# A change to a kernel

A Trainium2 kernel in raw Bass. Each change is traced through the code before it is run; then its result is given, and at the end why.

## The inputs

The reference program's inputs, by name, type and shape:

~~~text
x: float32 [64, 64, 256]
ctx_2048: float32 [64, 64, 256]
itok_BxS_0_1023: int32 [64, 64]
mask_BxS2_bk0: bool [64, 64]
L0_ffn_gate_w: float32 [32, 256]
L0_ffn_gate_bias: float32 [32]
L0_ffn_w1: float32 [32, 256, 128]
L0_ffn_w2: float32 [32, 128, 256]
L0_ffn_w3: float32 [32, 256, 128]
L0_ffn_shared_gate: float32 [256, 256]
L0_ffn_shared_up: float32 [256, 256]
L0_ffn_shared_down: float32 [256, 256]
L1_xattn_Wh: float32 [2, 128, 128]
L1_xattn_wg_w: float32 [256, 256]
L1_xattn_wo_w: float32 [256, 256]
L1_xattn_gn_gamma: float32 [256]
L1_xattn_gn_beta: float32 [256]
L1_ffn_in_gamma: float32 [256]
L1_ffn_in_beta: float32 [256]
L1_ffn_agg_w: float32 [256, 256]
L1_ffn_agg_b: float32 [256]
L1_ffn_pn_gamma: float32 [256]
L1_ffn_pn_beta: float32 [256]
L1_ffn_d1_w: float32 [256, 1024]
L1_ffn_d1_b: float32 [1024]
L1_ffn_d2_w: float32 [1024, 256]
L1_ffn_d2_b: float32 [256]
L1_ffn_bc_w: float32 [256, 256]
L1_ffn_bc_b: float32 [256]
L1_ffn_gate_w: float32 [256, 256]
L1_ffn_gate_b: float32 [256]
L1_ffn_out_gamma: float32 [256]
L1_ffn_out_beta: float32 [256]
L2_xattn_W_kvc: float32 [256, 64]
L2_xattn_W_dq: float32 [256, 96]
L2_xattn_W_uq: float32 [96, 2048]
L2_xattn_W_qr: float32 [96, 1024]
L2_xattn_W_uk: float32 [64, 2048]
L2_xattn_W_kr: float32 [64, 64]
L2_xattn_W_uv: float32 [64, 2048]
L2_xattn_W_o: float32 [2048, 256]
L2_ffn_w1: float32 [704, 256]
L2_ffn_w2: float32 [704, 256]
L2_ffn_w3: float32 [256, 704]
L3_xattn_gamma: float32 []
L3_ffn_gate_w: float32 [8, 256]
L3_ffn_w1: float32 [8, 256, 176]
L3_ffn_w2: float32 [8, 176, 256]
L3_ffn_w3: float32 [8, 256, 176]
L3_ffn_sw1: float32 [256, 176]
L3_ffn_sw2: float32 [176, 256]
L3_ffn_sw3: float32 [256, 176]
~~~

## The kernel

This version passes the check below. Parts that the changes do not touch are left out, as marked.

~~~python
from contextlib import ExitStack
import numpy as np
import concourse.bass as bass
from concourse import mybir
ALU = mybir.AluOpType
ACT = mybir.ActivationFunctionType
AX = mybir.AxisListType
F32 = mybir.dt.float32
BF16 = mybir.dt.bfloat16
# ... lines 10 to 15 stand in the diff
NT = N // P
DK = D // P
LN_EPS = 1e-5
NEG = -1e30
E0, TOP0, G0, TG0, F0, FS0, SCALE0 = 32, 4, 4, 2, 128, 256, 2.0
CAP0 = 2 * (256 * TOP0 // E0)
NX = N + CAP0
# ... lines 23 to 27 left out
HID2, EPS2 = 704, 1e-8
FT2 = -(-HID2 // P)
# ... lines 30 to 36 left out
LANES = 2
CREDIT = LANES
WIDE = 4
def ready(t, lanes=LANES):
    return t + 1 + lanes
def freed(t):
    return t + 1
# ... lines 44 to 58 left out
CONSTS = {}
_at = 0
for _name, _width in (("ident", 128), ("cos", 128), ("sin", 128), ("before", 128), ("iota", 64),
# ... lines 62 to 65 left out
def constants():
    c = np.zeros((P, CONST_W), np.float32)
    def put(name, v, rows=slice(0, P)):
# ... lines 69 to 75 left out
    put("cos", np.concatenate([cos, cos]), slice(64, 128))
    put("sin", np.concatenate([sin, -sin]), slice(64, 128))
    i = np.arange(P)
    put("before", (i[:, None] < i[None, :]).astype(np.float32))
# ... lines 80 to 84 left out
    put("decay", dm.transpose(1, 0, 2).reshape(S, H1 * S), slice(0, S))
# ... lines 86 to 89 left out
    low = (np.arange(G0)[None, :] < np.arange(G0)[:, None]).astype(np.float32)
    put("lower", low.reshape(1, 16))
# ... lines 92 to 96 left out
def open_sems(nc, ctx, names):
    OPENED.append(names)
    got = {n: nc.alloc_semaphore(f"{n}_{len(OPENED)}") for n in names.split()}
    HELD.extend(got.values())
    return got
def recycle(nc):
    nc.clear_and_free_semaphores(list(HELD))
    HELD.clear()
    nc.all_engine_barrier()
def give_credit(pool, sems, names, step=1):
    for n in names.split():
        pool.sem_inc(sems[n], CREDIT * step)
def half(ap):
# ... lines 110 to 115 stand in the diff
def newton_rstd(nc, c, link, src, mean, rstd, cols, eps):
    v = nc.vector
    m_even, m_odd = src[:, cols, 1], src[:, cols, 4]
    v_even, v_odd = src[:, cols, 2], src[:, cols, 5]
    mean, y = mean[:, cols], rstd[:, cols]
    row = lambda n: c.small[:, n, cols]
    v.tensor_tensor(mean, m_even, m_odd, ALU.add)
    v.tensor_tensor(row(0), m_even, m_odd, ALU.subtract)
# ... lines 124 to 131 left out
    for _ in range(3):
# ... lines 133 to 135 left out
EARLY, LATE4 = slice(0, NT - 4), slice(NT - 4, NT)
def finish_stats(nc, c, ch, cols, shift=None):
# ... lines 138 to 141 left out
def normalize(nc, c, out, t):
    return nc.vector.tensor_scalar(out, at_tile(c.x, t), c.mean[:, bass.ds(t, 1)], c.rstd[:, bass.ds(t, 1)],
                                   ALU.subtract, ALU.mult)
def transpose_tile(nc, c, bank, src):
    for k in range(DK):
        last = nc.tensor.transpose(bank[:, k * P:(k + 1) * P], src[:, k * P:(k + 1) * P], c.ident)
    return last
class Carve:
    def __init__(self, space):
        self.space, self.at = space, 0
    def take(self, rows, a, b):
        part = self.space[0:rows, self.at:self.at + a * b]
        self.at += a * b
        return part.rearrange("p (a b) -> p a b", a=a)
def stage_l0_attention(nc, c):
    with ExitStack() as ctx:
        sb = lambda n, sh, dt=F32: ctx.enter_context(nc.sbuf_tensor(n, sh, dt))
        CTX, LEAD, KR, R, CH = 10, 3, 6, 3, 4
# ... lines 160 to 164 left out
        xn = sb("xn_a", [P, R, D]); xT = sb("xT_a", [P, R, DK, P])
# ... lines 166 to 173 left out
        s = open_sems(nc, ctx, "stat_chain half_set consts_loaded a_weights a_masks a_pre a_gram a_wk a_prob_zero a_chain a_split "
                      "xn_ready feat_ready feat_copied v_ready v_copied keys_ready key_copied rot_ready keys_done "
                      "scores_ready soft_ready prob_ready probT_ready probT_copied read_ready x_done k_low_ready zero_set zeroed f_weights "
                      + " ".join(ctx_loaded + k_stored + x_loaded))
        block = ctx.enter_context(nc.Block())
        feat = c.bank[0][:, 0:D]
# ... lines 180 to 192 left out
        def _(sp):
# ... lines 194 to 198 left out
            def load_x(n):
                rows = slice(PER * n, PER * n + PER)
# ... lines 201 to 207 left out
            for dst, src in ((wh[:, :, :], c.d["wh"].rearrange("h d e -> d h e")),
# ... lines 209 to 211 left out
                sp.dma_start(dst, src).then_inc(s["a_weights"], 16)
# ... lines 213 to 221 left out
            for dst, src in c.first_weights:
                sp.dma_start(dst, src).then_inc(s["f_weights"], 16)
# ... lines 224 to 241 left out
        def _(pool):
            def split(t):
                parts, rest, src = k_parts[:, t % KR, :, :], k_rest[:, t % KR, :], ctx_in[:, t % CTX, :]
                pool.wait_ge(s[ctx_loaded[t % CTX]], 32 * (t // CTX) + 32)
                wait(pool, k_stored[t % KR], 48 * (t // KR))
                nc.gpsimd.tensor_copy(parts[:, 0, :], upper(src))
                nc.gpsimd.tensor_tensor(rest, src, upper(src), ALU.subtract).then_inc(s["a_split"], 1)
                pool.wait_ge(s["a_split"], t + 1)
                nc.gpsimd.tensor_copy(parts[:, 1, :], upper(rest))
                nc.gpsimd.tensor_tensor(parts[:, 2, :], rest, upper(rest), ALU.subtract).then_inc(s["k_low_ready"], 1)
# ... lines 252 to 263 left out
        def _(pe):
            def features(t):
                pe.wait_ge(s["xn_ready"], t + 1)
                wait(pe, "feat_copied", t)
                transpose_tile(nc, c, feat, xn[:, t % R, :]).then_inc(s["feat_ready"], 1)
# ... lines 269 to 287 left out
            def scores(t):
                pe.wait_ge(s["feat_copied"], t + 1)
                wait(pe, "x_done", t - 2)
                for b in range(2):
                    q = slice(64 * b, 64 * b + 64)
                    for k in range(DK):
                        last = nc.tensor.matmul(att(t)[q, 0:S], xT[:, t % R, k, q], ctxT[:, t % CTX, k, q],
# ... lines 295 to 315 left out
        def _(act):
# ... lines 317 to 320 left out
            def feat_copy(t):
                act.wait_ge(s["feat_ready"], t + 1)
                wait(act, "scores_ready", t + 1 - R)
                act.copy(xT[:, t % R, :, :].rearrange("p k n -> p (k n)"), feat).then_inc(s["feat_copied"], 1)
# ... lines 325 to 333 left out
            def exponent(t):
                act.wait_ge(s["soft_ready"], t + 1)
                wait(act, "probT_ready", t + 1 - R)
                for b in range(2):
                    q = slice(64 * b, 64 * b + 64)
# ... lines 339 to 348 left out
        def _(dve):
# ... lines 350 to 356 left out
            def norm(t):
# ... lines 358 to 364 left out
                wait(dve, "feat_ready", t + 1 - R)
                normalize(nc, c, xn[:, t % R, :], t).then_inc(s["xn_ready"], 1)
# ... lines 367 to 410 left out
def stage_l0_ffn(nc, c):
    with ExitStack() as ctx:
        sb = lambda n, sh, dt=F32: ctx.enter_context(nc.sbuf_tensor(n, sh, dt))
        NE, LATE, R, GROUP, HALF = NT * E0, NT // 2, 3, 4, NT // 2 * E0
# ... lines 415 to 418 left out
        xn = sb("xn_b", [P, R, D]); xT = sb("xT_b", [P, LATE, D]); sig = sb("sig_b", [P, 2, D]); hT = sb("hT_b", [P, 2, D])
# ... lines 420 to 442 left out
        feat = lambda t: c.bank[2 + t % 2][:, 0:D]
# ... lines 444 to 474 left out
        def _(pe):
# ... lines 476 to 478 left out
                transpose_tile(nc, c, feat(t), xn[:, t % R, :]).then_inc(s["feat_ready"], 1)
# ... lines 480 to 486 left out
            def hidden(t):
# ... lines 488 to 501 left out
            def clear(bank, n, stop):
                return nc.tensor.matmul(bank[:, 0:n], zeros_b[:, 0:P], zeros_b[:, 0:n], start=not stop, stop=stop,
                                        skip_group_check=True)
# ... lines 505 to 596 left out
        def _(dve):
# ... lines 598 to 612 left out
                v.tensor_tensor(hT[:, t % 2, :], hid(t)[:, D:2 * D], sig[:, t % 2, :], ALU.mult).then_inc(s["hT_ready"], 1)
            def add(t):
                dve.wait_ge(s["down_ready"], t + 1)
                v.tensor_tensor(c.x[:, t, :], down(t), c.x[:, t, :], ALU.add).then_inc(s["x_done"], 1)
# ... lines 617 to 662 left out
            def choose(q):
# ... lines 664 to 668 left out
                some = slice(tiles.start, tiles.stop)
# ... lines 670 to 749 left out
def stage_l0_experts(nc, c):
    with ExitStack() as ctx:
        sb = lambda n, sh, dt=F32: ctx.enter_context(nc.sbuf_tensor(n, sh, dt))
        W, XG, XT, Y = 4, 6, 3, 4
# ... lines 754 to 756 left out
        sig = sb("sig_e", [P, 2, F0]); hid = sb("hid_e", [P, 2, F0]); hT = sb("hT_e", [P, 2, P]); y = sb("y_e", [P, Y, D])
# ... lines 758 to 763 left out
        turned = lambda g: c.bank[2 + g % 2][:, 0:P]
        feat = lambda g: c.bank[4 + g % 2][:, 0:D]
# ... lines 766 to 805 left out
        def _(pe):
# ... lines 807 to 809 left out
                transpose_tile(nc, c, feat(g), xg[:, g % XG, 0:D]).then_inc(s["feat_ready"], 1)
            def hidden(g):
# ... lines 812 to 814 left out
                for k in range(DK):
                    for a in range(2):
                        last = nc.tensor.matmul(gates(g)[half_of(a), 0:2 * F0],
                                                xT[:, g % XT, k * P + CAP0 * a:k * P + CAP0 * a + CAP0],
                                                w13[:, g % W, a, k, :], start=(k == 0), stop=(k == DK - 1),
                                                skip_group_check=True)
# ... lines 821 to 824 left out
                nc.tensor.transpose(turned(g), hid[:, g % 2, :], c.ident).then_inc(s["turned_ready"], 1)
# ... lines 826 to 853 left out
            def copy(g):
                act.wait_ge(s["turned_ready"], g + 1)
                wait(act, "down_ready", g - 1)
                act.copy(hT[:, g % 2, :], turned(g)).then_inc(s["hT_ready"], 1)
# ... lines 858 to 889 left out
def stage_l1_scores(nc, c):
    with ExitStack() as ctx:
        sb = lambda n, sh, dt=F32: ctx.enter_context(nc.sbuf_tensor(n, sh, dt))
# ... lines 893 to 904 left out
        def feat(j): return c.bank[j][:, 0:D]
        def gate(j): return c.bank[j][:, D:2 * D]
        GR = NT // WIDE
        PIECES = [(0, 1), (1, 2), (2, WIDE)] + [(WIDE * g, WIDE * g + WIDE) for g in range(1, GR)]
        FINE = 2
        some = lambda u: slice(*PIECES[u])
# ... lines 911 to 962 left out
        def _(pe):
# ... lines 964 to 970 left out
                    transpose_tile(nc, c, feat(j), xn[:, j, :]).then_inc(s["feat_ready"], 1)
# ... lines 972 to 988 left out
            nc.tensor.matmul(total, zeros[:, 0:S], zeros[:, :], start=False, stop=True,
                             skip_group_check=True).then_inc(s["sum_done"], 1)
# ... lines 991 to 1011 left out
        def _(dve):
# ... lines 1013 to 1025 left out
            def quantize(n):
                src = raw12[:, n, :] if n < 2 else raw3[:, :, :].rearrange("p a b -> p (a b)")
                dst = c.w12[:, n, :] if n < 2 else c.w3[:, :, :].rearrange("p a b -> p (a b)")
                low = below[:, 0:DK * HID2 if n < 2 else FT2 * D]
# ... lines 1030 to 1074 left out
def stage_l1_mix(nc, c):
    with ExitStack() as ctx:
        sb = lambda n, sh, dt=F32: ctx.enter_context(nc.sbuf_tensor(n, sh, dt))
# ... lines 1078 to 1086 left out
        cols = lambda p: slice(2 * p, 2 * p + 2)
        mixed = lambda p: c.bank[p % 3]
        turned = lambda p: c.bank[3 + p % 2]
# ... lines 1090 to 1189 left out
                v.tensor_tensor(both, out(p)[:, :], both, ALU.add).then_inc(s["x_done"], 1)
# ... lines 1191 to 1204 left out
def stage_l1_think(nc, c):
    with ExitStack() as ctx:
        sb = lambda n, sh, dt=F32: ctx.enter_context(nc.sbuf_tensor(n, sh, dt))
        M = B
        FT = HID1 // P
        XT, TH, GR = 5, 2, NT // WIDE
# ... lines 1211 to 1222 left out
        xn = sb("xn_g", [P, NT, D]); gate = sb("gate_g", [P, NT, D]); xT = sb("xT_g", [P, XT, D])
# ... lines 1224 to 1236 left out
        feat = lambda t: c.bank[4 + t % 2][:, 0:D]
        lin = lambda t: c.bank[6 + t % 2][:, 0:D]
        SUMS = (6, 7, 0, 1)
        both = lambda p: c.bank[SUMS[p % 4]][:, :]
# ... lines 1241 to 1332 left out
                transpose_tile(nc, c, feat(t), xn[:, t, :]).then_inc(s["feat_ready"], 1)
# ... lines 1334 to 1407 left out
        def _(act):
# ... lines 1409 to 1426 left out
            for g in range(GR):
                act.wait_ge(s["biased_ready"], WIDE * g + WIDE)
                some = gate[:, WIDE * g:WIDE * g + WIDE, :]
# ... lines 1430 to 1553 left out
def stage_l2_attention(nc, c):
    with ExitStack() as ctx:
        sb = lambda n, sh, dt=F32: ctx.enter_context(nc.sbuf_tensor(n, sh, dt))
        HP = H2 // 2
        wdq, wq, wvo = c.wdq, c.wq, c.wvo
        xn = sb("xn_l", [P, LANES, D]); xT = sb("xT_l", [P, LANES, D]); qcT = sb("qcT", [QC, LANES, P])
# ... lines 1560 to 1564 left out
        s = open_sems(nc, ctx, "stat_chain stats_done l_zero xn_ready feat_ready feat_copied qc_ready qc_copied q_ready "
# ... lines 1566 to 1569 left out
        def halves(t, n):
            return 2 * t + n + 1 + 2 * CREDIT
# ... lines 1572 to 1577 left out
        feat = lambda j: bank(j, 3)[:, 0:D]
        down = lambda j: bank(j, 3)[0:QC, D:D + P]
        @block.gpsimd
        def _(pool):
# ... lines 1582 to 1587 left out
            def key_copy(t, j):
                pool.wait_ge(s["rope_added"], quarters(t - 1, 3))
                pool.wait_ge(s["scores_ready"], halves(t - LANES, 1))
                nc.gpsimd.tensor_copy(key[:, j, :], c.keysT[:, bass.ds(t * P, P)]).then_inc(s["key_ready"], 1)
            def softmax(t, j):
                pool.wait_ge(s["rope_added"], quarters(t, 3))
                for n in range(2):
                    pool.wait_ge(s["max_ready"], halves(t, n))
                    nc.gpsimd.tensor_tensor(sc[:, j, heads(n), :], sc[:, j, heads(n), :],
                                            mx[:, j, heads(n)].unsqueeze(2).broadcast_to([P, HP, S]),
                                            ALU.subtract).then_inc(s["shifted_ready"], 1)
                for n in range(2):
                    pool.wait_ge(s["sum_ready"], halves(t, n))
# ... lines 1601 to 1603 left out
            def rope_add(t, j):
                pool.wait_ge(s["key_ready"], ready(t))
                pool.wait_ge(s["prob_ready"], halves(t - 1, 1))
# ... lines 1607 to 1622 left out
        def _(pe):
            def features(t, j):
                pe.wait_ge(s["xn_ready"], ready(t))
                transpose_tile(nc, c, feat(j), xn[:, j, :]).then_inc(s["feat_ready"], 1)
            def compress(t, j):
                pe.wait_ge(s["feat_copied"], ready(t))
                for k in range(DK):
                    last = nc.tensor.matmul(down(j), wdq[:, k, :], xT[:, j, k * P:(k + 1) * P],
                                            start=(k == 0), stop=(k == DK - 1))
                last.then_inc(s["qc_ready"], 1)
            def queries(t, j):
                pe.wait_ge(s["qc_copied"], ready(t))
                pe.wait_ge(s["x_done"], freed(t))
# ... lines 1636 to 1639 left out
            def turn(t, j, n):
                pe.wait_ge(s["prob_ready"], halves(t, n))
# ... lines 1642 to 1645 left out
                last.then_inc(s["turned_ready"], 1)
            def read(t, j):
                pe.wait_ge(s["kv_ready"], ready(t))
                for n in range(2):
                    pe.wait_ge(s["turned_copied"], halves(t, n))
# ... lines 1651 to 1654 left out
            def project(t, j):
                for n in range(2):
                    pe.wait_ge(s["read_copied"], halves(t, n))
# ... lines 1658 to 1661 left out
            def scores(t, j):
                pe.wait_ge(s["nope_copied"], ready(t))
                pe.wait_ge(s["key_ready"], ready(t))
                for h in range(H2):
                    if h % 4 == 0:
                        pe.wait_ge(s["rope_added"], quarters(t, h // 4))
                    for b in range(2):
                        r = slice(64 * b, 64 * b + 64)
# ... lines 1670 to 1673 left out
            def step(t, j, left=3):
# ... lines 1675 to 1679 left out
                if left > 2:
                    compress(t + 2, j)
                    pe.wait_ge(s["qc_copied"], ready(t + 2))
# ... lines 1683 to 1693 left out
            with pe.Fori(0, NT // 2 - 1) as i:
                step(2 * i, 0)
                step(2 * i + 1, 1)
            step(NT - 2, 0, 2)
            step(NT - 1, 1, 1)
        @block.scalar
        def _(act):
            def norm(t):
                if t >= NT:
                    return
                act.wait_ge(s["feat_ready"], freed(t))
                nc.scalar.activation(xn[:, t % 2, :], c.x[:, t, :], ACT.Identity, bias=c.shift[:, t:t + 1],
                                     scale=c.rstd[:, t:t + 1]).then_inc(s["xn_ready"], 1)
            def features(t):
                if t >= NT:
                    return
                act.wait_ge(s["feat_ready"], ready(t))
                act.wait_ge(s["qc_ready"], freed(t))
                act.copy(xT[:, t % 2, :], feat(t % 2)).then_inc(s["feat_copied"], 1)
            def compress(t):
                if t >= NT:
                    return
                act.wait_ge(s["qc_ready"], ready(t))
                act.wait_ge(s["q_ready"], freed(t))
                act.copy(qcT[:, t % 2, :], down(t % 2)).then_inc(s["qc_copied"], 1)
            def exponent(t, j):
                for n in range(2):
                    act.wait_ge(s["shifted_ready"], halves(t, n))
                    nc.scalar.activation(sc[:, j, heads(n), :], sc[:, j, heads(n), :], ACT.Exp).then_inc(s["exp_ready"], 1)
            def turned(t, j, n):
                act.wait_ge(s["read_ready"], halves(t - LANES, 1))
                act.wait_ge(s["turned_ready"], halves(t, n))
                act.copy(scT[:, j, four(n), :].rearrange("p h n -> p (h n)"),
                         bank(j, 2 + n)[:, :]).then_inc(s["turned_copied"], 1)
            def read(t, j):
                act.wait_ge(s["out_ready"], freed(t))
                for n in range(2):
                    act.wait_ge(s["read_ready"], halves(t, n))
                    act.copy(rd[:, j, four(n), :].rearrange("p h (b q) -> p b h q", b=2),
                             bank(j, n)[:, :].rearrange("p (b h q) -> p b h q", b=2, h=4)).then_inc(s["read_copied"], 1)
            def nope(t, j):
                if t >= NT:
                    return
                act.wait_ge(s["q_ready"], ready(t))
                act.wait_ge(s["scores_ready"], halves(t - LANES, 1))
# ... lines 1739 to 1741 left out
            def values(t, j):
                if t >= NT:
                    return
                act.wait_ge(s["read_ready"], halves(t - LANES, 1))
# ... lines 1746 to 1761 left out
            for t in range(NT):
# ... lines 1763 to 1765 left out
                turned(t, j, 0)
                compress(t + 2)
                turned(t, j, 1)
# ... lines 1769 to 1773 left out
        def _(dve):
            v = nc.vector
            def rope(t, j):
                dve.wait_ge(s["q_ready"], ready(t))
                dve.wait_ge(s["scores_ready"], halves(t - LANES, 1))
# ... lines 1779 to 1785 left out
            def maxima(t, j, n):
                ch = Chain(dve, s["masked"], 2 * t + n)
                dve.wait_ge(s["scores_ready"], halves(t, n))
                dve.wait_ge(s["turned_ready"], halves(t - LANES, n))
# ... lines 1790 to 1793 left out
            def sums(t, j, n):
                ch = Chain(dve, s["summed"], 2 * t + n)
                dve.wait_ge(s["exp_ready"], halves(t, n))
                ch.link(v.tensor_reduce(sm[:, j, heads(n)], sc[:, j, heads(n), :], AX.X, ALU.add))
                v.reciprocal(sm[:, j, heads(n)], sm[:, j, heads(n)]).then_inc(s["sum_ready"], 1)
            def back(t, j):
                dve.wait_ge(s["out_ready"], ready(t))
                v.tensor_tensor(at_tile(c.x, t), bank(j, 2)[:, 0:D], at_tile(c.x, t), ALU.add).then_inc(s["x_done"], 1)
            def stats(t):
                dve.wait_ge(s["x_done"], ready(t))
                v.bn_stats(at_tile(c.bn, t), at_tile(c.x, t))
            def step(t, j):
# ... lines 1806 to 1817 left out
            sch = Chain(dve, s["stat_chain"])
# ... lines 1819 to 1824 left out
            with dve.Fori(0, NT // 2 - 1) as i:
                step(2 * i + 1, 1)
                step(2 * i + 2, 0)
            softened(NT - 1, 1)
            dve.wait_ge(s["sum_ready"], halves(NT - 1, 1))
            finish_stats(nc, c, sch, EARLY)
            back(NT - 1, 1)
            stats(NT - 2)
            stats(NT - 1)
def stage_l2_ternary(nc, c):
# ... lines 1835 to 1846 stand in the diff
        def up_chunks(j):
            rest_of = HID2 - 512
            mixed = c.bank[4 * j + 2]
            return [(0, slice(0, 512), c.bank[4 * j + 1][:, :]), (0, slice(512, HID2), mixed[:, 0:rest_of]),
                    (1, slice(0, 512), c.bank[4 * j + 3][:, :]), (1, slice(512, HID2), mixed[:, rest_of:2 * rest_of])]
        def turned(j, f):
            bank = c.bank[4 * j + (1 if f < 4 else 3)]
# ... lines 1854 to 1859 stand in the diff
                for j in range(2):
                    step(2 * i + j, j)
            step_before_last(NT - 2, 0)
            last_step(NT - 1, 1)
        PARTS = 6
        ONES = float(np.array([0x3F803F80], np.uint32).view(np.float32)[0])
        p_stored = ("p_stored0", "p_stored1")
# ... lines 1867 to 1870 left out
        def _(sp):
            sp.dma_start(c.gam3[:, :], c.d["gamma3"].broadcast_to([P, 1])).then_inc(s["m_loaded"], 16)
            sp.dma_start(c.wg3[:, :, :], c.d["g3w"].rearrange("(k p) n -> p k n", p=P)).then_inc(s["m_loaded"], 16)
            for n, name in enumerate(("s3w1", "s3w3")):
                sp.dma_start(c.w13s[:, :, n * HID3:(n + 1) * HID3],
                             c.d[name].rearrange("(k p) n -> p k n", p=P)).then_inc(s["m_loaded"], 16)
            sp.dma_start(c.w2s[:, :, :], c.d["s3w2"].rearrange("(k p) n -> p k n", p=HH3)).then_inc(s["m_loaded"], 16)
            sp.wait_ge(s["p_keys"], 2 * BUF3)
            for n in range(BUF3):
                both, cols = slice(2 * n, 2 * n + 2), slice(2 * n * H3, 2 * n * H3 + 2 * H3)
                k_rows = c.k_parts[:, :, cols, :].rearrange("c m h l -> (c m) (h l)")
                for m in range(3):
                    sp.dma_start(c.k3[3 * DQ3 * m:3 * DQ3 * (m + 1), both, :], k_rows).then_inc(s["p_loaded"], 16)
                sp.dma_start(c.vt3[:, n, :, :], c.d["ctx_cols"][n]).then_inc(s["p_loaded"], 16)
            for n in range(BUF3):
                both, cols = slice(2 * n, 2 * n + 2), slice(2 * n * H3, 2 * n * H3 + 2 * H3)
                sp.wait_ge(s["p_mid"], n + 1)
                sp.wait_ge(s["p_low"], n + 1)
                for m in range(3):
                    sp.dma_start(c.q_parts[m, :, cols, :].rearrange("c h l -> h c l"),
                                 c.parts3[:, n % 2, m, :]).then_inc(s[p_stored[n % 2]], 16)
                sp.wait_ge(s[p_stored[n % 2]], 48 * (n // 2) + 48)
                q_rows = c.q_parts[:, :, cols, :].rearrange("a c h l -> (a c) (h l)").unsqueeze(1)
                sp.dma_start(c.q3[0:ROWS3, both, :],
                             q_rows.broadcast_to([3 * DQ3, 3, 2 * H3 * D])).then_inc(s["p_loaded"], 16)
            sp.wait_ge(s["m_loaded"], 80)
# ... lines 1897 to 1918 stand in the diff
                if n >= 2:
                    pool.wait_ge(s["p_mid"], n - 1)
                    pool.wait_ge(s[p_stored[n % 2]], 48 * (n // 2))
                if n >= 1:
                    pool.wait_ge(s["p_low"], n)
                nc.gpsimd.tensor_tensor(rest3, c.xq3[:, n % 2, :], upper(c.xq3[:, n % 2, :]),
                                        ALU.subtract).then_inc(s["p_rest"], 1)
# ... lines 1926 to 1935 stand in the diff
                    r = t - 2 * BUF3
                    nc.gpsimd.memset(c.val3[:, :, r, :, :, :], 0.0).then_inc(s["p_values"], 1)
                elif t == 2 * BUF3 + 4:
                    nc.gpsimd.memset(c.ones3[:, :, :], 0.0).then_inc(s["p_ones"], 1)
                    pool.wait_ge(s["p_ones"], 1)
                    for i in range(4):
                        nc.gpsimd.memset(c.ones3[:, i, 8 * i:8 * i + 8], 1.0).then_inc(s["p_ones"], 1)
# ... lines 1943 to 1977 stand in the diff
                features(1, 1)
                upward(0, 0)
            def step(t, j):
                turn(t, j)
                upward(t + 1, 1 - j)
                features(t + 2, j)
# ... lines 1984 to 1988 left out
            def last_step(t, j):
                turn(t, j)
                downward(t, j)
            run(pe, before, step, step_before_last, last_step)
        @block.scalar
        def _(act):
# ... lines 1995 to 2003 stand in the diff
                last.then_inc(s["sig_ready"], 1)
# ... lines 2005 to 2018 stand in the diff
                    act.wait_ge(s[p_stored[n % 2]], 48 * (n // 2))
                act.copy(c.parts3[:, n % 2, 0, :], upper(c.xq3[:, n % 2, :])).then_inc(s["p_high"], 1)
            def mid(n):
                act.wait_ge(s["p_rest"], n + 1)
                act.copy(c.parts3[:, n % 2, 1, :], upper(c.rest3[:, n % 2, :])).then_inc(s["p_mid"], 1)
            def step(t, j):
# ... lines 2025 to 2032 left out
                turned_copy(t, j)
                sigmoid(t + 1, 1 - j)
            run(act, before, step, step_before_last, turned_copy)
        @block.vector
        def _(dve):
            v = nc.vector
# ... lines 2039 to 2058 stand in the diff
            sch = Chain(dve, s["stat_chain"])
            def scaled_stats(cols):
                finish_stats(nc, c, sch, cols)
                sch.link(v.tensor_scalar(c.rstd[:, cols], c.rstd[:, cols], float(np.float32(DQ3) ** np.float32(-0.5)), None,
                                         ALU.mult))
# ... lines 2064 to 2078 stand in the diff
                n = part_of(t, 0)
                if n is not None:
                    if n >= 2:
                        dve.wait_ge(s["p_high"], n - 1)
# ... lines 2083 to 2094 stand in the diff
    with ExitStack() as ctx:
        sb = lambda n, sh, dt=F32: ctx.enter_context(nc.sbuf_tensor(n, sh, dt))
        R = ROWS3
        BUF, LEAD, QU = BUF3, 2, 4
        NP1, NE, AHEAD = 4, 8, 4
        SUMMED = range(0, QU - 1)
        q, k, vt, val, ones, gam = c.q3, c.k3, c.vt3, c.val3, c.ones3, c.gam3
        xq, rest, parts = c.xq3, c.rest3, c.parts3
# ... lines 2103 to 2110 left out
        unit_sems = "scores_ready max_ready turned_ready exp_ready sum_ready"
        tile_sems = "max_high max_split max_turned rows_ready val_ready out_copied rec_ready on_ready x_done"
        s = open_sems(nc, ctx, "stat_chain pe_passed pool_passed sp_passed act_passed dve_passed used_ready "
                      "xq_ready high_ready rest_ready mid_ready low_ready "
# ... lines 2115 to 2144 left out
        def run(eng, tile):
            for n in range(BUF):
                tile(At(0, n))
            for g in range(1, NT // BUF - 1):
                for n in range(BUF):
                    tile(At(g, n))
            for n in range(BUF):
                tile(At(NT // BUF - 1, n))
# ... lines 2153 to 2155 left out
        def _(sp):
            def store(a):
                wait(sp, "mid_ready", a.t + 1)
                settle(sp, s["sp_passed"])
                wait(sp, "low_ready", a.t + 1)
# ... lines 2161 to 2164 left out
            def load(a):
                sp.wait_ge(s[stored[a.n % 2]], 48 * (uses(a) + 1))
                settle(sp, s["sp_passed"])
                cols, both = bass.ds(2 * a.t * H3, 2 * H3), slice(2 * a.n, 2 * a.n + 2)
# ... lines 2169 to 2182 left out
            def tile(a):
# ... lines 2184 to 2187 left out
                if a.exists(BUF):
                    sp.wait_ge(s["turned_ready"], unit_ready(a.t, 3, 3))
# ... lines 2190 to 2192 left out
            run(sp, tile)
        @block.gpsimd
        def _(pool):
# ... lines 2196 to 2200 left out
            for name in ("xq_ready", "high_ready", "rest_ready", "mid_ready", "low_ready"):
# ... lines 2202 to 2216 left out
            def split_max(a):
# ... lines 2218 to 2222 left out
                nc.gpsimd.tensor_tensor(mx[:, a.n, 1, :], mx[:, a.n, 0, :], mx_high[:, :],
                                        ALU.subtract).then_inc(s["max_split"], 1)
# ... lines 2225 to 2229 left out
            def rest_and_low(a):
# ... lines 2231 to 2233 left out
                wait(pool, "low_ready", a.t)
# ... lines 2235 to 2237 left out
                nc.gpsimd.tensor_tensor(rest[:, b, :], xq[:, b, :], upper(xq[:, b, :]),
                                        ALU.subtract).then_inc(s["rest_ready"], 1)
                wait(pool, "rest_ready", a.t + 1)
                settle(pool, s["pool_passed"])
                nc.gpsimd.tensor_tensor(parts[:, b, 2, :], rest[:, b, :], upper(rest[:, b, :]),
                                        ALU.subtract).then_inc(s["low_ready"], 1)
            def finish(a):
                pool.wait_ge(s["rec_ready"], tile_ready(a.t))
                pool.wait_ge(s["x_done"], tile_ready(a.t) - 1)
# ... lines 2247 to 2249 left out
                nc.gpsimd.tensor_tensor(at_tile(c.x, a.t), at_tile(c.x, a.t), on[:, :], ALU.add).then_inc(s["x_done"], 1)
# ... lines 2251 to 2265 left out
            run(pool, tile)
            finish(At(NT // BUF - 1, BUF - 1))
        @block.tensor
        def _(pe):
            def score(a, i, r, turned=None):
# ... lines 2271 to 2273 left out
                if turned is not None:
                    pe.wait_ge(s["rows_ready"], tile_ready(turned.t))
# ... lines 2276 to 2289 left out
            def score_turned(a, i, r):
# ... lines 2291 to 2298 left out
                last.then_inc(s["turned_ready"], 1)
            def read(a, i):
# ... lines 2301 to 2307 left out
                for lt in range(DK):
                    for r in range(4):
                        nc.tensor.matmul(readout[32 * r:32 * r + 32, 0:D], val[:, a.n % 2, r, i, lt, :],
                                         e[:, slot(i, r), lt, :], start=(i == 0 and lt == 0),
                                         stop=(i == QU - 1 and lt == DK - 1), skip_group_check=True)
                for lt in ((None,) if i in SUMMED else range(DK)):
                    for r in range(4):
                        src = es[:, slot(i, r), :] if lt is None else e[:, slot(i, r), lt, :]
                        last = nc.tensor.matmul(readout[32 * r:32 * r + 32, D:2 * D], ones[:, i, :], src,
                                                start=False, stop=(lt == DK - 1), skip_group_check=True)
# ... lines 2318 to 2342 left out
        def _(act):
# ... lines 2344 to 2348 left out
            def high(a):
# ... lines 2350 to 2353 left out
                act.copy(parts[:, b, 0, :], upper(xq[:, b, :])).then_inc(s["high_ready"], 1)
            def mid(a):
                b = a.n % 2
                wait(act, "rest_ready", a.t + 1)
                if a.exists(-2):
                    act.wait_ge(s[stored[b]], 48 * uses(a))
                act.copy(parts[:, b, 1, :], upper(rest[:, b, :])).then_inc(s["mid_ready"], 1)
            def out_copy(a):
                act.wait_ge(s["used_ready"], quad_ready(a.t, 3))
                act.wait_ge(s["x_done"], tile_ready(a.t) - 2)
# ... lines 2364 to 2405 left out
                dve.wait_ge(s["x_done"], tile_ready(a.t))
# ... lines 2407 to 2433 left out
def stage_l3_moe(nc, c):
    with ExitStack() as ctx:
        sb = lambda n, sh, dt=F32: ctx.enter_context(nc.sbuf_tensor(n, sh, dt))
        GR, PER, RING = NT // WIDE, 3, 5
        FRONT, FIRST = GR * PER, NT - 4
# ... lines 2439 to 2458 left out
        sig = sb("sig_3", [P, 2, HID3]); hid = sb("hid_3", [P, 2, HID3]); hT = sb("hT_3", [HH3, 2, 2 * P])
# ... lines 2460 to 2470 left out
        turned = lambda u: c.bank[2 + (u % 2 if u > FIRST else 0)][0:HH3, 0:2 * P]
        out = lambda u: c.bank[6 + u % 2 if u >= FIRST else 7][:, 0:D]
        early = lambda t: c.bank[4 + t % 2][:, 0:D]
        feat = lambda n: c.bank[4 + n % 2][:, 0:D]
# ... lines 2475 to 2479 left out
        some = lambda i: slice(WIDE * i, WIDE * i + WIDE)
# ... lines 2481 to 2565 left out
        def _(pe):
# ... lines 2567 to 2598 left out
            def hidden(u):
                wait(pe, "hid_ready", u - 1)
                if not routed(u):
                    pe.wait_ge(s["feat_copied"], tile(u) + 1)
# ... lines 2603 to 2620 left out
                transpose_tile(nc, c, feat(n), got[:, n % GOT, 0:D]).then_inc(s["feat_ready"], 1)
# ... lines 2622 to 2680 left out
            def copy(u):
                act.wait_ge(s["turned_ready"], u + 1)
                wait(act, "down_ready", u - 1)
                act.copy(hT[:, u % 2, :], turned(u)).then_inc(s["hT_ready"], 1)
# ... lines 2685 to 2711 left out
        def _(dve):
# ... lines 2713 to 2757 left out
            def tables():
# ... lines 2759 to 2764 left out
                at, step = 0, 1
                while step < E3:
                    v.tensor_copy(ends[:, 1 - at, 0:step], ends[:, at, 0:step])
                    ch.link(v.tensor_tensor(ends[:, 1 - at, step:E3], ends[:, at, step:E3], ends[:, at, 0:E3 - step], ALU.add))
                    at, step = 1 - at, 2 * step
# ... lines 2770 to 2858 left out
def layers(nc, c):
    with ExitStack() as tern:
        c.w12 = tern.enter_context(nc.sbuf_tensor("w12", [P, 2, DK * HID2], BF16))
        c.w3 = tern.enter_context(nc.sbuf_tensor("w3q", [P, FT2, D], BF16))
# ... lines 2863 to 2913 left out
def build_program(nc, d):
# ... lines 2915 to 2918 left out
    with ExitStack() as ctx:
        sb = lambda n, sh, dt=F32: ctx.enter_context(nc.sbuf_tensor(n, sh, dt))
        c.bank = [ctx.enter_context(nc.psum_tensor(f"bank{k}", [P, 512], F32)) for k in range(8)]
# ... lines 2922 to 2928 left out
        part = lambda n: c.const[:, CONSTS[n][0]:CONSTS[n][1]]
        c.ident, c.cos, c.sin, c.before, c.iota = (part(n) for n in ("ident", "cos", "sin", "before", "iota"))
# ... lines 2931 to 2937 left out
        c.k_parts = nc.dram_tensor("k_parts", (DQ3, 3, B * H3, D), BF16, kind="Internal").ap()
# ... lines 2939 to 2996 left out
~~~

## The check

Each version is built for the chip and then run in the instruction-level simulator with its race detector on. The run must end, and the outputs must be finite and agree with the reference within bounds. A version can fail by a data race, a semaphore race, a deadlock, NaN or inf, wrong values, a read of memory that it has not written, or a refusal by the build. The simulator fills memory that was never written with NaN and refuses most reads of bytes that still belong to an earlier tile.

## Change 1, to the kernel above

~~~diff
--- before.py
+++ after.py
@@ -10,6 +10,7 @@
 I32 = mybir.dt.int32
 U32 = mybir.dt.uint32
 U8 = mybir.dt.uint8
+F32R = mybir.dt.float32r
 P = 128
 B, S, D = 64, 64, 256
 N = B * S
@@ -110,6 +111,8 @@
     return ap.rearrange("p (k n) -> p k n", k=DK)
 def upper(ap):
     return ap.bitcast(BF16)[:, 1::2]
+def whole(ap):
+    return ap.bitcast(F32)
 def at_tile(ap, t):
     return ap[:, bass.ds(t, 1), :].rearrange("p a n -> p (a n)")
 RSQRT_SEED = 0x5F3759DF
@@ -1835,12 +1838,12 @@
     with ExitStack() as ctx:
         sb = lambda n, sh, dt=F32: ctx.enter_context(nc.sbuf_tensor(n, sh, dt))
         HW = FT2 * P
-        w12, w3 = c.w12, c.w3
-        xn = sb("xn_t", [P, LANES, D]); xT = sb("xT_t", [P, LANES, D]); rest = sb("rest_t", [P, LANES, D])
-        low = sb("low_t", [P, LANES, D], BF16); sig = sb("sig_t", [P, LANES, HID2]); hT = sb("hT_tern", [P, LANES, HW])
-        hrest = sb("hrest_t", [P, LANES, HW]); hlow = sb("hlow_t", [P, LANES, HW], BF16)
-        s = open_sems(nc, ctx, "stat_chain p_xq p_high p_rest p_mid p_low p_keys p_values p_ones p_stored0 p_stored1 p_loaded m_loaded pad_set xn_ready feat_ready feat_copied rest_ready "
-                      "low_ready up_ready sig_ready h_ready turned_ready hT_ready hrest_ready hlow_ready down_ready "
+        w12 = sb("w12_t", [P, 2, DK * HID2], F32R); w3 = sb("w3_t", [P, FT2, D], F32R)
+        xn = sb("xn_t", [P, LANES, D]); sig = sb("sig_t", [P, LANES, HID2])
+        xhigh = sb("xhigh_t", [P, LANES, D], F32R); xlow = sb("xlow_t", [P, LANES, D], F32R)
+        hhigh = sb("hhigh_t", [P, LANES, HW], F32R); hlow = sb("hlow_t", [P, LANES, HW], F32R)
+        s = open_sems(nc, ctx, "stat_chain p_xq p_high p_rest p_mid p_low p_keys p_values p_ones p_stored0 p_stored1 p_loaded m_loaded pad_set wgate_ready wup_ready w3_ready xn_ready feat_ready xhigh_ready "
+                      "xlow_ready gate_ready up_ready sig_ready h_ready turned_ready hhigh_ready hlow_ready down_ready "
                       "x_done add_chain")
         block = ctx.enter_context(nc.Block())
         def feat(j): return c.bank[4 * j]
@@ -1854,6 +1857,8 @@
             return bank[0:min(P, HID2 - f * P), (f % 4) * P:(f % 4 + 1) * P]
         def out(j):
             return c.bank[4 * j + 2][:, 0:D]
+        def halves(t, n):
+            return 2 * t + n + 1 + 2 * CREDIT
         def run(eng, before, step, step_before_last, last_step):
             before()
             for i in range(0, NT // 2 - 1):
@@ -1897,22 +1902,15 @@
             sp.wait_ge(s["p_loaded"], 80 * BUF3)
         @block.gpsimd
         def _(pool):
-            give_credit(pool, s, "xn_ready feat_ready feat_copied rest_ready low_ready up_ready sig_ready h_ready "
-                        "turned_ready hT_ready hrest_ready hlow_ready down_ready x_done")
-            nc.gpsimd.memset(hT[:, :, :], 0.0).then_inc(s["pad_set"], 1)
-            def x_low(t, j):
-                pool.wait_ge(s["rest_ready"], ready(t))
-                pool.wait_ge(s["up_ready"], freed(t))
-                nc.gpsimd.tensor_tensor(low[:, j, :], rest[:, j, :], upper(rest[:, j, :]),
-                                        ALU.subtract).then_inc(s["low_ready"], 1)
-            def hidden_low(t, j):
-                pool.wait_ge(s["hrest_ready"], ready(t))
-                pool.wait_ge(s["down_ready"], freed(t))
-                nc.gpsimd.tensor_tensor(hlow[:, j, :], hrest[:, j, :], upper(hrest[:, j, :]),
-                                        ALU.subtract).then_inc(s["hlow_ready"], 1)
+            give_credit(pool, s, "xn_ready feat_ready xhigh_ready xlow_ready gate_ready up_ready sig_ready h_ready "
+                        "turned_ready down_ready x_done")
+            give_credit(pool, s, "hhigh_ready hlow_ready", 2)
             def before():
-                x_low(0, 0)
-                x_low(1, 1)
+                nc.gpsimd.tensor_copy(w12[:, 1, :], c.w12[:, 1, :]).then_inc(s["wup_ready"], 1)
+                for a in (hhigh, hlow):
+                    nc.gpsimd.memset(whole(a[:, :, 5 * P:HW]), 0.0).then_inc(s["pad_set"], 1)
+                pool.wait_ge(s["pad_set"], 2)
+                pool.wait_ge(s["wup_ready"], 1)
             def rest_and_low(n):
                 rest3, parts = c.rest3[:, n % 2, :], c.parts3[:, n % 2, :, :]
                 pool.wait_ge(s["p_xq"], n + 1)
@@ -1926,10 +1924,8 @@
                 pool.wait_ge(s["p_rest"], n + 1)
                 nc.gpsimd.tensor_tensor(parts[:, 2, :], rest3, upper(rest3), ALU.subtract).then_inc(s["p_low"], 1)
             def step(t, j):
-                hidden_low(t, j)
-                x_low(t + 2, j)
+                pool.wait_ge(s["xlow_ready"], ready(t))
                 if t < 2 * BUF3:
-                    pool.wait_ge(s["low_ready"], ready(t + 2))
                     nc.gpsimd.memset(c.k3[64:ROWS3 + 2, t, :].bitcast(F32), ONES).then_inc(s["p_keys"], 1)
                     pool.wait_ge(s["p_keys"], t + 1)
                 elif t < 2 * BUF3 + 4:
@@ -1943,35 +1939,43 @@
                 n = part_of(t, 1)
                 if n is not None:
                     rest_and_low(n)
-            run(pool, before, step, hidden_low, hidden_low)
+            run(pool, before, step, lambda t, j: None, lambda t, j: None)
         @block.tensor
         def _(pe):
             def features(t, j):
                 pe.wait_ge(s["xn_ready"], ready(t))
-                pe.wait_ge(s["feat_copied"], freed(t))
+                pe.wait_ge(s["xlow_ready"], freed(t))
                 transpose_tile(nc, c, feat(j), xn[:, j, :]).then_inc(s["feat_ready"], 1)
             def upward(t, j):
-                pe.wait_ge(s["low_ready"], ready(t))
+                pe.wait_ge(s["xlow_ready"], ready(t))
                 pe.wait_ge(s["x_done"], freed(t))
-                for n, hidden, dst in up_chunks(j):
+                chunks = up_chunks(j)
+                for n, done in enumerate(("gate_ready", "up_ready")):
+                    if t == 0:
+                        pe.wait_ge(s[("wgate_ready", "wup_ready")[n]], 1)
                     for k in range(DK):
                         cols = slice(k * P, (k + 1) * P)
-                        for part, lhsT in enumerate((upper(xT[:, j, cols]), upper(rest[:, j, cols]), low[:, j, cols])):
-                            last = nc.tensor.matmul(dst, lhsT, w12[:, n, HID2 * k + hidden.start:HID2 * k + hidden.stop], start=(k == 0 and part == 0),
-                                                    stop=(k == DK - 1 and part == 2))
-                last.then_inc(s["up_ready"], 1)
+                        for part, lhsT in enumerate((xhigh[:, j, cols], xlow[:, j, cols])):
+                            for _, hidden, dst in chunks[2 * n:2 * n + 2]:
+                                last = nc.tensor.matmul(dst, lhsT, w12[:, n, HID2 * k + hidden.start:HID2 * k + hidden.stop],
+                                                        start=(k == 0 and part == 0), stop=(k == DK - 1 and part == 1),
+                                                        skip_group_check=True)
+                    last.then_inc(s[done], 1)
             def turn(t, j):
                 pe.wait_ge(s["h_ready"], ready(t))
                 for f in range(FT2):
                     last = nc.tensor.transpose(turned(j, f), sig[:, j, f * P:min(HID2, f * P + P)], c.ident)
                 last.then_inc(s["turned_ready"], 1)
             def downward(t, j):
-                pe.wait_ge(s["hlow_ready"], ready(t))
+                if t == 0:
+                    pe.wait_ge(s["w3_ready"], 1)
                 for f in range(FT2):
+                    if f in (0, 4):
+                        pe.wait_ge(s["hlow_ready"], halves(t, f // 4))
                     cols = slice(f * P, (f + 1) * P)
-                    for part, lhsT in enumerate((upper(hT[:, j, cols]), upper(hrest[:, j, cols]), hlow[:, j, cols])):
+                    for part, lhsT in enumerate((hhigh[:, j, cols], hlow[:, j, cols])):
                         last = nc.tensor.matmul(out(j), lhsT, w3[:, f, :], start=(part == 0 and f == 0),
-                                                stop=(part == 2 and f == FT2 - 1))
+                                                stop=(part == 1 and f == FT2 - 1))
                 last.then_inc(s["down_ready"], 1)
             def before():
                 features(0, 0)
@@ -1995,9 +1999,9 @@
             def feat_copy(t, j):
                 act.wait_ge(s["feat_ready"], ready(t))
                 act.wait_ge(s["up_ready"], freed(t))
-                act.copy(xT[:, j, :], feat(j)[:, 0:D]).then_inc(s["feat_copied"], 1)
+                act.copy(xhigh[:, j, :], feat(j)[:, 0:D]).then_inc(s["xhigh_ready"], 1)
             def sigmoid(t, j):
-                act.wait_ge(s["up_ready"], ready(t))
+                act.wait_ge(s["gate_ready"], ready(t))
                 act.wait_ge(s["turned_ready"], freed(t))
                 for n, hidden, src in up_chunks(j)[0:2]:
                     last = nc.scalar.activation(sig[:, j, hidden], src, ACT.Sigmoid)
@@ -2005,14 +2009,16 @@
             def turned_copy(t, j):
                 act.wait_ge(s["turned_ready"], ready(t))
                 act.wait_ge(s["down_ready"], freed(t))
-                act.copy(hT[:, j, 0:4 * P], c.bank[4 * j + 1][:, :])
-                act.copy(hT[:, j, 4 * P:5 * P], turned(j, 4))
-                act.copy(hT[0:HID2 - 5 * P, j, 5 * P:6 * P], turned(j, 5)).then_inc(s["hT_ready"], 1)
+                act.copy(hhigh[:, j, 0:4 * P], c.bank[4 * j + 1][:, :]).then_inc(s["hhigh_ready"], 1)
+                act.copy(hhigh[:, j, 4 * P:5 * P], turned(j, 4))
+                act.copy(hhigh[0:HID2 - 5 * P, j, 5 * P:6 * P], turned(j, 5)).then_inc(s["hhigh_ready"], 1)
             def before():
-                act.wait_ge(s["pad_set"], 1)
                 feat_copy(0, 0)
                 feat_copy(1, 1)
+                act.copy(w3[:, :, :].rearrange("p a b -> p (a b)"),
+                         c.w3[:, :, :].rearrange("p a b -> p (a b)")).then_inc(s["w3_ready"], 1)
                 sigmoid(0, 0)
+                act.wait_ge(s["pad_set"], 2)
             def high(n):
                 act.wait_ge(s["p_xq"], n + 1)
                 if n >= 2:
@@ -2039,20 +2045,28 @@
             def norm(t, j):
                 dve.wait_ge(s["feat_ready"], freed(t))
                 normalize(nc, c, xn[:, j, :], t).then_inc(s["xn_ready"], 1)
-            def x_rest(t, j):
-                dve.wait_ge(s["feat_copied"], ready(t))
-                dve.wait_ge(s["low_ready"], freed(t))
+            def x_low(t, j):
+                dve.wait_ge(s["xhigh_ready"], ready(t))
                 dve.wait_ge(s["up_ready"], freed(t))
-                v.tensor_tensor(rest[:, j, :], xT[:, j, :], upper(xT[:, j, :]), ALU.subtract).then_inc(s["rest_ready"], 1)
+                v.tensor_tensor(xlow[:, j, :], feat(j)[:, 0:D], whole(xhigh[:, j, :]), ALU.subtract).then_inc(s["xlow_ready"], 1)
             def hidden(t, j):
                 dve.wait_ge(s["sig_ready"], ready(t))
+                dve.wait_ge(s["up_ready"], ready(t))
                 for n, cols, src in up_chunks(j)[2:4]:
                     last = v.tensor_tensor(sig[:, j, cols], src, sig[:, j, cols], ALU.mult)
                 last.then_inc(s["h_ready"], 1)
-            def hidden_rest(t, j):
-                dve.wait_ge(s["hT_ready"], ready(t))
+            def hidden_low(t, j):
+                dve.wait_ge(s["hhigh_ready"], halves(t, 0))
                 dve.wait_ge(s["down_ready"], freed(t))
-                v.tensor_tensor(hrest[:, j, :], hT[:, j, :], upper(hT[:, j, :]), ALU.subtract).then_inc(s["hrest_ready"], 1)
+                if t == 0:
+                    dve.wait_ge(s["pad_set"], 2)
+                v.tensor_tensor(hlow[:, j, 0:4 * P], c.bank[4 * j + 1][:, :], whole(hhigh[:, j, 0:4 * P]),
+                                ALU.subtract).then_inc(s["hlow_ready"], 1)
+                dve.wait_ge(s["hhigh_ready"], halves(t, 1))
+                v.tensor_tensor(hlow[:, j, 4 * P:5 * P], turned(j, 4), whole(hhigh[:, j, 4 * P:5 * P]), ALU.subtract)
+                some = slice(0, HID2 - 5 * P)
+                v.tensor_tensor(hlow[some, j, 5 * P:6 * P], turned(j, 5), whole(hhigh[some, j, 5 * P:6 * P]),
+                                ALU.subtract).then_inc(s["hlow_ready"], 1)
             def add(t, j):
                 dve.wait_ge(s["down_ready"], ready(t))
                 add_and_stats(nc, c, Chain(dve, s["add_chain"], 2 * t), t, out(j), 1.0, s["x_done"])
@@ -2064,15 +2078,16 @@
             def before():
                 norm(0, 0)
                 norm(1, 1)
-                x_rest(0, 0)
-                x_rest(1, 1)
+                v.tensor_copy(w12[:, 0, :], c.w12[:, 0, :]).then_inc(s["wgate_ready"], 1)
+                x_low(0, 0)
+                x_low(1, 1)
                 finish_stats(nc, c, sch, LATE4)
                 hidden(0, 0)
             def step(t, j):
                 norm(t + 2, j)
-                hidden_rest(t, j)
+                hidden_low(t, j)
                 hidden(t + 1, 1 - j)
-                x_rest(t + 2, j)
+                x_low(t + 2, j)
                 add(t, j)
                 if t == 4:
                     scaled_stats(slice(0, BUF3))
@@ -2083,12 +2098,12 @@
                         dve.wait_ge(s["p_rest"], n - 1)
                     normalize(nc, c, c.xq3[:, n % 2, :], n).then_inc(s["p_xq"], 1)
             def step_before_last(t, j):
-                hidden_rest(t, j)
+                hidden_low(t, j)
                 hidden(t + 1, 1 - j)
                 scaled_stats(slice(BUF3, NT - 4))
                 add(t, j)
             def last_step(t, j):
-                hidden_rest(t, j)
+                hidden_low(t, j)
                 add(t, j)
             run(dve, before, step, step_before_last, last_step)
 def stage_l3_attention(nc, c):
~~~

### Trace

1. The hunks in order, without judgement:
- Adds `F32R` and `whole(ap)`, a bitcast to F32.
- Ternary stage tensors: `w12_t`, `w3_t`, `xhigh_t`, `xlow_t`, `hhigh_t`, `hlow_t` in F32R replace `xT`, `rest`, `low`, `hT`, `hrest` and BF16 `hlow`. Semaphores `wgate_ready`, `wup_ready`, `w3_ready`, `xhigh_ready`, `xlow_ready`, `gate_ready` and `hhigh_ready` arrive.
- Adds `halves(t, n)`.
- Pool: credits, up-weight copy, two pad memsets; both low computations leave, and `step` waits on `xlow_ready`.
- PE: two parts instead of three. Gate and up now signal separately; `downward` waits by halves.
- ACT: writes `xhigh` and `hhigh` and copies `w3`. `sigmoid` waits on `gate_ready`.
- DVE: gate-weight copy, `x_low` and `hidden_low` from PSUM, `hidden` waits on `up_ready`; the step lists are renamed.

2. Space. The new tensors take 11264 (w12) + 6144 (w3) + 2048 (xn) + 5632 (sig) + 4096 (xhigh, xlow) + 12288 (hhigh, hlow) = 41472 B per partition. The old set took 2048 + 2048 + 2048 + 1024 + 5632 + 6144 + 6144 + 3072 = 28160 B. Growth is 13312 B. The stage's other residents are in omitted lines, so no total can be formed.

3. Are the credits consistent? Single semaphores start at `CREDIT` = 2 and `ready(0)` = 3, so one event satisfies tile 0. `hhigh_ready` and `hlow_ready` start at 4. `halves(0,0)` = 5 and `halves(0,1)` = 6, with two increments per tile. For t = 10 the values are 25 and 26, after 20 + 4 + 1 and 20 + 4 + 2. `gate_ready`, `xhigh_ready` and `xlow_ready` are all in the credit list. The weight semaphores and `pad_set` have none and are waited for at 1, 1, 1 and 2. The counts agree.

4. Who writes the weights first? DVE copies `w12[:, 0, :]` and increments `wgate_ready`. Pool copies `w12[:, 1, :]`, and ACT copies `w3`. PE waits for each at t = 0, before the first matmul of each kind. `run` uses Python `range`, so `t == 0` is a plain test. Later tiles follow in PE program order. This closes.

5. Startup order. PE runs features 0 and 1, then upward 0. DVE runs norm 0 and 1, the weight copy, then `x_low(0)`, which waits for ACT's `feat_copy(0)`. ACT copies both features, then `w3`, then waits for gate 0. Pool's copy and memsets wait on nobody. PE upward 0 needs `xlow_ready` >= 3 and the two weights, all reachable. No cycle arises.

6. Reuse of x buffers. `feat_copy(2, 0)` waits `up_ready` >= `freed(2)` = 3, which is upward(0) finished, and upward(0) itself waited for `x_low(0)`. Both readers of `xhigh` are therefore done. `features(2, 0)` waits `xlow_ready` >= 3, so ACT and DVE have both read bank 0. ACT reads bank 4j first, and DVE reads it only after `xhigh_ready`, so those reads do not overlap. This closes.

7. Reuse and padding of h buffers. The pads cover all 128 partitions of columns 640:768. ACT waits `pad_set` 2 before its first `turned_copy`, and DVE waits the same at t = 0. ACT and DVE then overwrite partitions 0:64, leaving zeros in 64:128. `turned_copy(2)` and `hidden_low(2)` wait `down_ready` >= 3, which covers downward(0). PE waits half 0 at f = 0 and half 1 at f = 4. The second half is 4P:6P, with the increment on the last DVE op. This closes.

8. Do ACT and DVE meet in a bank while copying the turned tiles? After the first `hhigh_ready`, DVE reads bank 4j+1. ACT moves on to `turned(j, 4)` and `turned(j, 5)`, which lie in bank 4j+3. DVE touches bank 4j+3 only after `halves(t, 1)`. The banks differ, and this closes.

9. Operands. DVE's subtractions have one PSUM input and one SBUF input, which the Trainium skill permits. Pool touches SBUF only. Matmul outputs are 512, 192 and 256 fp32 columns, each inside a bank. Both matmul operands are F32R. The pad is written through an F32 view and read by PE as F32R; the Trainium skill does not say whether the builder objects. That remains a small build risk.

10. Accumulation flags. In the gate pass, `start` falls at k = 0, part 0, once in bank 4j+1 and once in mixed bank 4j+2; their groups interleave but lie in different banks. The up pass then starts in bank 4j+3 and again in mixed bank 4j+2. The second `start` in the mixed bank clears bits, not data, and the gate group is already complete. The values survive.

11. Can `sigmoid` run while PE is still in the mixed bank? Old code incremented only after both passes: `last.then_inc(s["up_ready"], 1)`, with the sigmoid waiting on it. New code runs `last.then_inc(s[done], 1)` inside the n loop. For t = 0, j = 0, `gate_ready` reaches 3 after four gate matmul pairs. ACT then passes `act.wait_ge(s["gate_ready"], ready(t))` and reads `up_chunks(0)[0:2]`: bank 1 columns 0:512, then bank 2 columns 0:192.

12. PE after the same increment runs n = 1 with `chunks[2:4]`: bank 3 columns 0:512 and bank 2 columns 192:384, four times each (k = 0, 1 by part 0, 1). All writes cover 128 partitions. Does anything hold them until the sigmoid has read? Between the passes stands only `wup_ready` at t = 0; later tiles have nothing. The `x_done` wait comes before the gate pass. The sigmoid's `turned_ready` wait concerns tile t-2. So ACT's read of bank 2 is unordered against PE's four writes to it. Bytes are disjoint, but bank and quadrants are the same.

13. Does timing separate them? By the Trainium skill's PSUM page, a TensorE write with a ScalarE read on one bank and quadrant collides even at disjoint columns, and must be guarded by bank. The first sigmoid instruction covers 512 elements at 0.833 ns plus about 190 ns, some 600 ns. PE's up pass streams 4 × 704 columns: at least about 1.17 µs at 2.4 GHz. The second sigmoid instruction thus begins inside the up pass. At tile 1 the banks are 5, 6 and 7 and the pattern repeats; the last tile, NT-1 with j = 1, does the same.

14. Does DVE's `hidden` share the problem? It waits both `sig_ready` and `up_ready`, so both PE and ACT have left the mixed bank. `downward` writes bank 4j+2 columns 0:256 only after `h_ready` and the turned chain. Those accesses are ordered.

15. Weighing. The arithmetic, counts and buffer reuse close. The fault met first is in upward(0) against sigmoid(0): PE writes bank 2 columns 192:384 while ACT reads bank 2 columns 0:192, with no semaphore between them. A build objection to F32R handling or space is possible but unsupported. The forecast is a PSUM bank conflict; the remaining doubt is whether the detector reports disjoint columns.

Verdict before the run: it fails with a data race (chance of passing: 27 in 100).

### Result

The version failed with a data race.

~~~text
PsumBankConflict: PSUM bank conflict (core 0): Activation READ(bank2) and the earlier PE WRITE(bank2) both use PSUM bank 2, partitions 0-31, and nothing orders them: the earlier instruction is PE instruction #4435 and engine Activation is only synchronized with PE instructions through #4427.
Prior Instruction I-10987 :  PE Matmult out=[dt.float32@bank2_set+192:[[512, 128], [1, 192]]] in=[dt.float32r@w12_t_set+2624:[[2816, 128], [1, 192]], dt.float32r@xlow_t_set+128:[[512, 128], [1, 128]]] start_tensor_calc=False stop_tensor_calc=True tile_size=(128, 128) tile_position=(0, 0)  update:S[up_ready_8]++1
Current Instruction I-12351 : ACT Activation out=[dt.float32@sig_t_set+512:[[1408, 128], [1, 192]]] in=[dt.float32@bank2_set:[[512, 128], [1, 192]], 0, 1, 0] func=ActivationFunctionType.Sigmoid  update:S[sig_ready_8]++1
~~~

## Trying a fix

Steps 11 to 13 found it: the PE matmul into `bank2_set+192`, updating `up_ready_8`, is unordered with Activation's 192-column read of bank 2. Only the second sigmoid chunk uses the mixed bank, so it must wait for `up_ready`; the first, in bank 4j+1, can keep `gate_ready`.

~~~diff
--- before.py
+++ after.py
@@ -2005,4 +2005,6 @@
                 act.wait_ge(s["turned_ready"], freed(t))
                 for n, hidden, src in up_chunks(j)[0:2]:
+                    if hidden.start == 512:
+                        act.wait_ge(s["up_ready"], ready(t))
                     last = nc.scalar.activation(sig[:, j, hidden], src, ACT.Sigmoid)
                 last.then_inc(s["sig_ready"], 1)
~~~

`up_ready` follows the last mixed-bank write of the tile, so Activation's read of bank 4j+2 is ordered behind it. `hidden` still waits for `sig_ready` before DVE reads that bank. PE's up pass needs nothing from this sigmoid, so no cycle arises, and the counts are unchanged. The first chunk shares no bank with the up pass. What remains is a fault hidden so far, such as F32R precision against the reference or an ordering in left-out lines. Chance of passing: 82 in 100.

The patched version passed the check.

The pass confirms that the missing order between the up pass and the second sigmoid chunk was the reported fault; the patched version was not run on a chip. The patch cures it. It gives up the early start for the 192-column chunk and keeps it for the first. Another place is `up_chunks`, where the gate tail could leave the shared bank. "`up_ready` follows the last mixed-bank write of the tile" is false: `downward` later writes `out(j)` there, ordered through `h_ready` and the turned chain.

## Why change 1 failed

The rule is the Trainium skill's PSUM page: a TensorE write and a ScalarE read on one bank and quadrant at the same time collide even at disjoint columns, with an error and mostly wrong reads. The passing kernel had the same banks, but its `sigmoid` waited for `up_ready`, incremented once after both passes. A chip would be harmed if the two overlap; not run there.

The trace in hindsight. The forecast was right, and steps 11 and 12 decided it. Step 13's timing is an estimate, and its conclusion that the second sigmoid instruction "thus begins inside the up pass" does not follow: it leaves out that `wup_ready` can delay the up pass at t = 0, and that the copies ACT runs before each `sigmoid` can delay the sigmoid. The overlap is possible, not shown; the missing order is enough for the checker. Step 2 could form no space total because of left-out lines. The failing run shows that the detector does report disjoint columns. The pass of the patched version, which keeps the F32R pads written through `whole` and the added 13312 B, settles that the build accepts the pads and that the space fits.

To carry over. When one completion semaphore is split so that a reader starts earlier, list by PSUM bank and quadrant, not by column, what the producer still writes after the new increment, and compare it with the banks the reader touches.
